# A change to a kernel

A Trainium2 kernel in raw Bass for eight cores. Each change is traced through the code before it is run; then its result is given, and at the end why.

## The inputs

From the reference program:

~~~python
kernel_name = 'mk_sandwich_d1_jaxref_1024_1348f0'
def setup_inputs(seed: int = 0):
    np.random.seed(seed)
    _w = jnp.asarray
    def _L0_attn_setup():
        import jax, jax.numpy as jnp
        import numpy as np
        H = 16
        D = 64
        W = 256
        def _sliding_window_attn(q, k, v, S):
            B = q.shape[0]
            C = S // W
            qc = q.reshape(B, H, C, W, D)
            def window(x):
                xp = jnp.pad(x, ((0, 0), (0, 0), (W, W), (0, 0)))
                xr = xp.reshape(B, H, C + 2, W, D)
                return jnp.concatenate([xr[:, :, i:i + C] for i in range(3)], axis=3)
            kc, vc = (window(k), window(v))
            i = jnp.arange(W)[:, None]
            j = jnp.arange(3 * W)[None, :]
            band = jnp.abs(j - W - i) <= W
            kpos = jnp.arange(C)[:, None, None] * W + (j - W)[None]
            valid = band[None] & (kpos >= 0) & (kpos < S)
            scores = jnp.einsum('bhcqd,bhckd->bhcqk', qc, kc)
            scores = jnp.where(valid[None, None], scores, -jnp.inf)
            probs = jax.nn.softmax(scores, axis=-1)
            out = jnp.einsum('bhcqk,bhckd->bhcqd', probs, vc)
            return out.reshape(B, H, S, D)
        key = jax.random.key(seed)
        ks = jax.random.split(key, 7)
        B, S, E = (2, 4096, 1024)
        init = lambda k, shape: jax.random.normal(k, shape, jnp.float32) * 0.02
        return {'hidden_states': jax.random.normal(ks[0], (B, S, E), jnp.float32), 'Wq': init(ks[1], (E, E)), 'bq': init(ks[2], (E,)), 'Wk': init(ks[3], (E, E)), 'bk': init(ks[4], (E,)), 'Wv': init(ks[5], (E, E)), 'bv': init(ks[6], (E,))}
    _L0_attn_in = _L0_attn_setup()
    def _L0_ffn_setup():
        import jax, jax.numpy as jnp
        import numpy as np
        HIDDEN = 1024
        INTER = 4096
        key = jax.random.key(seed)
        k1, k2, k3, k4, k5 = jax.random.split(key, 5)
        hidden_states = jax.random.normal(k1, (4, 2048, HIDDEN), dtype=jnp.float32)
        W1 = jax.random.normal(k2, (HIDDEN, INTER), dtype=jnp.float32) * (1.0 / np.sqrt(HIDDEN))
        b1 = jax.random.normal(k3, (INTER,), dtype=jnp.float32) * 0.02
        W2 = jax.random.normal(k4, (INTER, HIDDEN), dtype=jnp.float32) * (1.0 / np.sqrt(INTER))
        b2 = jax.random.normal(k5, (HIDDEN,), dtype=jnp.float32) * 0.02
        return {'hidden_states': hidden_states, 'W1': W1, 'b1': b1, 'W2': W2, 'b2': b2}
    _L0_ffn_in = _L0_ffn_setup()
    _d = {
        "L0_attn_hidden_states": _L0_attn_in["hidden_states"],
        "L0_attn_Wq": _L0_attn_in["Wq"],
        "L0_attn_bq": _L0_attn_in["bq"],
        "L0_attn_Wk": _L0_attn_in["Wk"],
        "L0_attn_bk": _L0_attn_in["bk"],
        "L0_attn_Wv": _L0_attn_in["Wv"],
        "L0_attn_bv": _L0_attn_in["bv"],
        "L0_ffn_W1": _L0_ffn_in["W1"],
        "L0_ffn_b1": _L0_ffn_in["b1"],
        "L0_ffn_W2": _L0_ffn_in["W2"],
        "L0_ffn_b2": _L0_ffn_in["b2"],
    }
    _x0 = _d["L0_attn_hidden_states"]
    _d["L0_attn_hidden_states"] = jax.random.normal(jax.random.fold_in(jax.random.key(seed), 1), (4, 8192, 1024), dtype=_x0.dtype)
    del _x0
    return _d
~~~

## The kernel

This version passes the check below. Parts that the changes do not touch are left out, as marked.

~~~python
import numpy as np
import ml_dtypes
import concourse.bass as bass
import concourse.mybir as mybir
from concourse.bass_utils import run_bass_kernel_spmd
F32 = mybir.dt.float32
BF16 = mybir.dt.bfloat16
AX = mybir.AxisListType.X
ALU = mybir.AluOpType
ACT = mybir.ActivationFunctionType
E = 1024
H = 16
D = 64
SEQ = 8192
TOK = 4096
HT = TOK + 256
FIRST = 2
NKT = FIRST + HT // 128
NGRP = NKT // 4
NQUAD = TOK // 512
NU = NQUAD * 8
RING = 8
VRING = 12
VW = H * 65
EPS = 1e-5
INTER = 4096
NST = TOK // 512
ARENA = 16512
PAIR_OF = {3: 0, 4: 1, 2: 2, 7: 2, 0: 3, 5: 3, 1: 4, 6: 4}
PAIR_TILES = {0: (3,), 1: (4,), 2: (2, 7), 3: (0, 5), 4: (1, 6)}
MASKED = {0: (384, 512, 0), 1: (0, 128, 128), 2: (256, 512, 0), 3: (0, 256, 0), 4: (128, 384, 0)}
def q_range(t):
    return max(0, t - 4), min(3, t)
def first_key(g, i):
    return max(i, FIRST - 4 * g)
def q_tiles(g):
    return [q for q in range(4 * g - 2, 4 * g + 2) if 0 <= q < 4 * NQUAD]
def ring_runs(tile, n):
    out = []
    done = 0
    while done < n:
        slot = (tile + done) % RING
        run = min(n - done, RING - slot)
        out.append((done * 128, slot * 128, run * 128))
        done += run
    return out
def tiles_of(g):
    return range(max(FIRST, 4 * g), 4 * g + 4)
def halves(name):
    return [("pj", name, 0), ("pj", name, 1)]
def kq(g, c):
    return halves(("k", g, c)) + (halves(("q", g, c)) if q_tiles(g) else [])
def vee(g, half):
    return [p for t in tiles_of(g) for p in halves(("v", t, half))]
BATCHES = [(2, 2), (4, 2), (6, 2)] + [(4 * g, 4) for g in range(2, NGRP)]
BATCH_OF = {t: n for n, (t0, m) in enumerate(BATCHES) for t in range(t0, t0 + m)}
def norm(n):
    t0, m = BATCHES[n]
    tiles = range(t0, t0 + m)
    return ([(kind, t) for t in tiles for kind in ("l0", "l1")] + [("rs", n), ("nm", n)] +
            [(kind, t) for t in tiles for kind in ("ap", "tr")])
def turned(n):
    t0, m = BATCHES[n]
    return [("pt", t, half) for t in range(t0, t0 + m) for half in range(2)]
def prelude():
    return (norm(0) + turned(0) + norm(1) + kq(0, 0) + kq(0, 1) + turned(1) + norm(2) +
            kq(0, 2) + turned(2) + kq(1, 0) + kq(1, 1))
PREP = ("a0", "a1", "am", "ax", "b0", "b1", "bn", "st")
def slot_order():
    first, last = -7, 5 * (NU - 1) + 11
    extra = {s: [] for s in range(first, last)}
    def spread(parts, s0, s1):
        for i, part in enumerate(parts):
            extra[s0 + i * (s1 - s0) // len(parts)].append(part)
    spread(kq(1, 2) + vee(0, 0) + kq(0, 3) + kq(1, 3) + vee(1, 0), -7, 6)
    late = vee(0, 1) + vee(1, 1)
    parts = []
    for c in range(4, 8):
        parts += kq(0, c) + kq(1, c) + late[len(late) * (c - 4) // 8 * 2:len(late) * (c - 3) // 8 * 2]
    spread(parts, 6, 25)
    spread(vee(2, 0) + vee(2, 1), 26, 43)
    for i in range(4):
        extra[-6 + i] += [("l0", 8 + i), ("l1", 8 + i)]
        extra[2 * i].append(("ap", 8 + i))
        extra[3 + 2 * i].append(("tr", 8 + i))
    extra[-2] += [("rs", BATCH_OF[8]), ("nm", BATCH_OF[8])]
    for w in range(NQUAD):
        s0 = 40 * w
        for c in range(8):
            if w > 0:
                k0, k1, q0, q1 = kq(w + 1, c)
                for i, part in enumerate((k0, k1, q0, q1)):
                    extra[s0 + 5 * c - 14 + i].append(part)
        g = w + 2
        if w > 0 and g < NGRP:
            parts = vee(g, 0) + vee(g, 1)
            for i in range(8):
                extra[s0 + 5 + 5 * i].append(parts[2 * i])
                extra[s0 + 6 + 5 * i].insert(0, parts[2 * i + 1])
            lead = 10 if w > 1 else 0
            for i in range(4):
                t = 4 * g + i
                extra[s0 - lead - 26 + 5 * i].append(("l0", t))
                extra[s0 - lead - 25 + 5 * i].append(("l1", t))
                extra[s0 - lead - 9 + 2 * i].append(("ap", t))
                extra[s0 - lead - 7 + 2 * i].append(("tr", t))
            extra[s0 - lead - 10] += [("rs", BATCH_OF[4 * g]), ("nm", BATCH_OF[4 * g])]
    for k in range(4):
        s0 = 245 + 14 * k
        extra[s0 - 2].append(("ld", 0, k))
        for i, step in enumerate(PREP):
            extra[s0 + 4 + (3 * i + 1) // 2].append((step, 0, k))
    for i in range(16):
        extra[50 + 11 * i].append(("cast", i % 2 + 1, i // 2))
    for s, piece in ((270, 6), (273, 7), (288, 4), (290, 5), (292, 0), (294, 2), (308, 1), (309, 3)):
        extra[s].append(("w1", piece))
    for s, piece in ((303, 0), (304, 2), (322, 1), (322, 3)):
        extra[s].append(("w2l", piece))
    spread([p for ci in H_EARLY for p in halves(("h", 0, ci))], 305, last)
    order = []
    for s in range(first, last):
        u, p = divmod(s + 7, 5)
        if u < NU:
            order.append(("S", u, p))
        u, p = divmod(s, 5)
        if 0 <= u < NU:
            order.append(("T", u, p))
        u, r = divmod(s - 7, 5)
        if 0 <= u < NU and r < 4:
            order += [("PV", u, 2 * r), ("PV", u, 2 * r + 1)]
        if s % 5 == 3 and (s + 2) // 5 < NU:
            order.append(("mT", (s + 2) // 5))
        order += extra[s]
    return order
H_EARLY = [24, 25, 26, 27, 28, 29, 30, 31, 16, 17, 18, 19]
H_FIRST = H_EARLY + [20, 21, 22, 23] + [4 * k + i for k in (0, 2, 1, 3) for i in range(4)]
W2_FIRST = [4 * k + i for k in (0, 2, 1, 3, 4, 5, 6, 7) for i in range(4)]
def ffn_order():
    order = []
    for s in range(NST):
        if s > 0:
            order.append(("f1", s - 1, 3))
        for i, ci in enumerate(H_FIRST if s == 0 else range(32)):
            if i >= len(H_EARLY) or s > 0:
                order.append(("h", s, ci))
            if s > 0 and i == 1:
                order.append(("f2", s - 1, 3))
            step_of, m = (i - len(H_EARLY), 5) if s == 0 else (i, 8)
            if s + 1 < NST and step_of >= 0:
                k, r = divmod(step_of, m)
                if r == 0:
                    order.append(("ld", s + 1, k))
                if r == m // 2:
                    order += [(step, s + 1, k) for step in PREP[:4]]
                if r == m - 1:
                    order += [(step, s + 1, k) for step in PREP[4:]]
        if s + 1 < NST:
            order.append(("xt", s + 1))
        for tt in range(4):
            order.append(("w2", s, tt))
            if tt < 3 or s + 1 == NST:
                order += [("f1", s, tt), ("f2", s, tt)]
    return order
def build_program():
    nc = bass.Bass("TRN2", target_bir_lowering=False)
    x_d = nc.dram_tensor("x", [HT, E], F32, kind="ExternalInput")
    wk_d = nc.dram_tensor("wk", [8, 128, E], F32, kind="ExternalInput")
    wq_d = nc.dram_tensor("wq", [8, 128, E], F32, kind="ExternalInput")
    wv_d = nc.dram_tensor("wv", [2, 128, 4096], F32, kind="ExternalInput")
    w1_d = nc.dram_tensor("w1", [8, 128, 4096], F32, kind="ExternalInput")
    w2_d = nc.dram_tensor("w2", [8, 128, 4096], F32, kind="ExternalInput")
    bq_d = nc.dram_tensor("bq", [128, 8], F32, kind="ExternalInput")
    bk_d = nc.dram_tensor("bk", [128, 8], F32, kind="ExternalInput")
    b1_d = nc.dram_tensor("b1", [128, 32], F32, kind="ExternalInput")
    bv_d = nc.dram_tensor("bv", [128, E], F32, kind="ExternalInput")
    b2_d = nc.dram_tensor("b2", [128, E], F32, kind="ExternalInput")
    masks_d = nc.dram_tensor("masks", [128, 512], BF16, kind="ExternalInput")
    ident_d = nc.dram_tensor("ident", [128, 128], BF16, kind="ExternalInput")
    o_d = nc.dram_tensor("o", [TOK, E], F32, kind="ExternalOutput")
    ctx_d = nc.dram_tensor("ctx", [TOK, E], F32, kind="Internal")
    x2_d = nc.dram_tensor("x2", [TOK, E], F32, kind="Internal")
    w1b_d = nc.dram_tensor("w1b", [8, 128, 4096], BF16, kind="Internal")
    w2b_d = nc.dram_tensor("w2b", [8, 128, 4096], BF16, kind="Internal")
    top = ARENA
    def place(name, shape, dtype, at=None):
        nonlocal top
        size = shape[1] * (4 if dtype == F32 else 2)
        if at is None:
            at = top
            top += (size + 31) // 32 * 32
        return nc.alloc_sbuf_tensor_at(name, shape, dtype, offset=at)
    ident = place("ident_sb", [128, 128], BF16)
    ones = place("ones_sb", [128, 128], BF16)
    masks = place("masks_sb", [128, 512], BF16)
    bk = place("bk_sb", [128, 8], F32)
    bq = place("bq_sb", [128, 8], F32)
    bqs = place("bqs_sb", [128, 8], F32)
    b1 = place("b1_sb", [128, 32], F32)
    b2 = place("b2_sb", [128, E], F32)
    eps = place("eps_sb", [128, 1], F32)
    st = place("st_sb", [128, 48], F32)
    mv = place("mv_sb", [128, 8], F32)
    lv = place("lv_sb", [128, 4], F32)
    rs = place("rs_sb", [128, 4], F32)
    nm = place("nm_sb", [128, 4], F32)
    neg = place("neg_sb", [128, 48], F32)
    rl = place("rl_sb", [128, 8], F32)
    pst = place("pst_sb", [128, 36], F32)
    pmv = place("pmv_sb", [128, 6], F32)
    plv = place("plv_sb", [128, 3], F32)
    prs = place("prs_sb", [128, 3], F32)
    pnm = place("pnm_sb", [128, 3], F32)
    nma = place("nma_sb", [128, 32], F32)
    fnm = place("fnm_sb", [128, 2], F32)
    r1 = top
    r2 = r1 + 65536
    rh = r2 + 49152
    r3 = rh + 16384
    r4 = r3 + 32768
    r5 = r4 + 28672
    assert r5 + 12288 <= nc.sbuf_usable_end
    wk = place("wk_sb", [128, 8192], BF16, r1)
    wq = place("wq_sb", [128, 8192], BF16, r1 + 16384)
    wv = place("wv_sb", [128, 8192], BF16, r1 + 32768)
    xnT = [place(f"xnT_sb{i}", [128, 4096], BF16, at) for i, at in enumerate((r1 + 49152, r1 + 57344, rh))]
    kT = place("kT_sb", [128, 8 * RING * 128], BF16, r2)
    qT = place("qT_sb", [128, 8 * RING * 128], BF16, r2 + 16384)
    pT = [place("pT_sb0", [128, 5120], BF16, r2 + 32768), place("pT_sb1", [128, 5120], BF16, r5)]
    cx = [place(f"cx_sb{i}", [128, 512], F32, r2 + 43008 + 2048 * i) for i in range(3)]
    xe = [place(f"xe_sb{i}", [128, E], F32, r2 + 32768 + 4096 * i) for i in range(4)]
    v_sb = place("v_sb", [128, VRING * VW], BF16, r3)
    bv = place("bv_sb", [128, E], F32, r3 + 24960)
    mT = [place(f"mT_sb{i}", [128, 512], BF16, r3 + 29056 + 1024 * i) for i in range(2)]
    x_sb = [place(f"x_sb{i}", [128, E], F32, r4 + 4096 * i) for i in range(4)]
    xn = [place(f"xn_sb{i}", [128, E], BF16, r4 + 16384 + 2048 * i) for i in range(4)]
    mh = [place(f"mh_sb{i}", [128, 512], BF16, r5 + 10240 + 1024 * i) for i in range(2)]
    w1 = place("w1_sb", [128, 32768], BF16, r1)
    w2a = place("w2a_sb", [128, 24576], BF16, r2)
    w2b = place("w2b_sb", [128, 8192], BF16, r3 + 16384)
    ha = place("ha_sb", [128, 8192], BF16, rh)
    hb = place("hb_sb", [128, 8192], BF16, r3)
    x2 = [place(f"x2_sb{i}", [128, E], F32, r4 + 4096 * i) for i in range(2)]
    cl = place("cl_sb", [128, E], F32, r4 + 8192)
    xn2 = [place(f"xn2_sb{i}", [128, E], BF16, r4 + 12288 + 2048 * i) for i in range(4)]
    x2T = place("x2T_sb", [128, 4096], BF16, r4 + 20480)
    f_sb = [place(f"f_sb{i}", [128, E], F32, r5 + 4096 * i) for i in range(2)]
    xo = place("xo_sb", [128, E], F32, r5 + 8192)
    def x_of(t):
        return xe[t - 4] if 4 <= t < 8 else x_sb[t % 4]
    def h_of(ci):
        return hb[:, ci * 512:ci * 512 + 512] if ci < 16 else ha[:, (ci - 16) * 512:(ci - 15) * 512]
    def w2_of(ic):
        return w2a[:, ic * 1024:ic * 1024 + 1024] if ic < 24 else w2b[:, (ic - 24) * 1024:(ic - 23) * 1024]
    ps = nc.alloc_psum_tensor("ps", [128, 4096], F32)
    ps_S = ps[:, 0:1024]
    ps_T = ps[:, 1024:2048]
    ps_V = [ps[:, 2048 + 512 * i:2048 + 512 * i + 260] for i in range(2)]
    ps_J = [ps[:, 3072 + 512 * i:3584 + 512 * i] for i in range(2)]
    ps_h = [ps[:, 512 * i:512 * (i + 1)] for i in range(4)]
    ps_f = [ps[:, 2048 + 1024 * i:3072 + 1024 * i] for i in range(2)]
    sem = nc.alloc_semaphore
    s_const = sem("const_loaded")
    s_wk = [sem(f"wk_loaded{c}") for c in range(8)]
    s_wq = [sem(f"wq_loaded{c}") for c in range(8)]
    s_wv = [sem(f"wv_loaded{c}") for c in range(2)]
    s_set = sem("constants_set")
    s_x = [sem(f"x_loaded{i}") for i in range(4)]
    s_xe = [sem(f"x_early_loaded{i}") for i in range(4)]
# ... lines 269 to 323 left out
    pre = prelude()
    order = pre + slot_order()
    forder = ffn_order()
    use, filled, emptied = {}, {}, {}
    n_a = n_v = 0
    for it in order:
        name = it[1] if it[0] == "pj" else it if it[0] == "mT" else None
        if name is None:
            continue
        if name not in use:
            use[name] = len(use)
        if it[0] == "mT" or it[2] == 1:
            filled[name] = len(filled) + 1
            if name[0] == "v":
# ... lines 338 to 348 left out
    h_user = {n: name for name, n in h_no.items()}
    h_last = {s: max(n for it, n in h_no.items() if it[1] == s) + 1 for s in range(NST)}
    def pair_no(u, p):
        return 5 * u + p + 1
    def prep_no(s, k):
        return 4 * s + k
    def turned_x(g):
        return [(s_ta, 4 * g + 2), (s_tv, 4 * g + 2)] if g < 2 else [
            (s_xt[g % 3][i], 16 * (g // 3 + g % 3 // 2)) for i in range(4)]
    def turn_view(t, half):
        g, i = divmod(t, 4)
        return xnT[g][:].rearrange("p (c t) -> p c t", c=8)[:, 4 * half:4 * half + 4, 128 * i:128 * i + 128]
    def turn_bank(t, half):
        n = t % 2 * 2 + half
        return ps[:, 512 * n:512 * n + 512]
    def x_loaded(t):
        if 4 <= t < 8:
            return s_xe[t - 4], 16
        return s_x[t % 4], 16 * max(1, t // 4 - (1 if t % 4 < FIRST else 0))
    def tensor_program(pe):
        pe.wait_ge(s_const, 16 * 5)
        pe.wait_ge(s_set, 5)
        for it in order:
            kind = it[0]
            if kind == "S":
# ... lines 374 to 485 left out
                                       wv[:, hv * 4096 + e8 * 512:hv * 4096 + e8 * 512 + 512],
                                       start=(e8 == 0), stop=(e8 == 7))
                    else:
                        w = wk if name[0] == "k" else wq
                        c = name[2]
                        qts = q_tiles(g)
                        a = (qts[0] - 4 * g + 2) * 128 if name[0] == "q" else (tiles_of(g)[0] - 4 * g) * 128
                        m = 128 * len(qts if name[0] == "q" else tiles_of(g))
                        mm = pe.matmul(out[:, 0:m], w[:, c * 1024 + e8 * 128:c * 1024 + e8 * 128 + 128],
                                       xnT[g % 3][:, e8 * 512 + a:e8 * 512 + a + m],
                                       start=(e8 == 0), stop=(e8 == 7))
                    if e8 == 0 and n >= 2:
                        mm._wait_ge(*emptied[user[n - 2]])
                if half == 1:
                    mm.then_inc(s_pj, 1)
        pe.wait_ge(s_ex, 5 * NU)
        pe.wait_ge(s_mx, 5 * NU)
        for it in forder:
            kind, s = it[0], it[1]
            if kind == "h":
                ci = it[2]
                n = h_no[it]
                if s == 0 and ci % 4 == 0:
                    pe.wait_ge(s_w1[ci // 4], 16)
                if s > 0 and ci == 0:
                    pe.wait_ge(s_x2t, 64 * (s + 1))
                for e8 in range(8):
                    mm = pe.matmul(ps_h[n % 4], w1[:, ci * 1024 + e8 * 128:ci * 1024 + e8 * 128 + 128],
                                   x2T[:, e8 * 512:e8 * 512 + 512], start=(e8 == 0), stop=(e8 == 7))
                    if e8 == 0 and n >= 4:
                        mm._wait_ge(*h_done[h_user[n - 4]])
                mm.then_inc(s_h, 1)
            elif kind == "w2":
                tt = it[2]
                n = 4 * s + tt
                if n == 0:
                    pe.wait_ge(s_cx, 2 * NU)
                if n == 1:
                    pe.wait_ge(s_ja, n_a)
                    pe.wait_ge(s_jv, n_v)
                if n >= 2:
                    pe.wait_ge(s_f0, n - 1)
                ics = W2_FIRST if s == 0 else range(32)
                for i, ic in enumerate(ics):
                    if n == 0 and i % 4 == 0:
                        pe.wait_ge(s_w2[ic // 4], 16)
                    for eh in range(2):
                        mm = pe.matmul(ps_f[n % 2][:, 512 * eh:512 * eh + 512],
                                       h_of(ic)[:, tt * 128:tt * 128 + 128],
                                       w2_of(ic)[:, eh * 512:eh * 512 + 512],
                                       start=(i == 0), stop=(i == 31))
                        if tt == 0 and eh == 0:
                            mm._wait_ge(*h_done[("h", s, ic)])
                mm.then_inc(s_w, 1)
    def vector_program(v):
        v.memset(ones[:], 1.0).then_inc(s_set, 1)
        v.memset(eps[:], EPS).then_inc(s_set, 1)
        v.memset(mh[0][:], 0.0).then_inc(s_set, 1)
        v.memset(mh[1][:], 0.0).then_inc(s_set, 1)
        v.memset(v_sb[:].rearrange("p (s d) -> p s d", d=65)[:, :, 64:65], 1.0).then_inc(s_set, 1)
        def prepare(it):
            kind, s, k = it
            n = prep_no(s, k)
            xt = x2[n % 2]
            if kind == "a0":
                v.bn_stats(pst[:, 0:6], cl[:, 0:512])._wait_ge(s_cl, 16 * (n + 1)).then_inc(s_p1, 1)
            elif kind == "a1":
                v.bn_stats(pst[:, 6:12], cl[:, 512:1024])._wait_ge(s_cl, 16 * (n + 1)).then_inc(s_p1, 1)
                v.bn_aggr(pmv[:, 0:2], pst[:, 0:12])._wait_ge(s_p1, 4 * n + 2).then_inc(s_p2, 1)
            elif kind == "am":
                v.scalar_tensor_tensor(nma[:, n:n + 1], pmv[:, 0:1], -1.0, prs[:, 0:1],
                                       op0=ALU.mult, op1=ALU.mult)._wait_ge(s_p4, 2 * n + 1).then_inc(s_p5, 1)
            elif kind == "ax":
                v.wait_ge(s_x2[n % 2], 16 * (n // 2 + 1))
                v.scalar_tensor_tensor(xt[:], cl[:], prs[:, 0:1], xt[:],
                                       op0=ALU.mult, op1=ALU.add)._wait_ge(s_p4, 2 * n + 1).then_inc(s_xa, 1)
            elif kind == "b0":
                v.bn_stats(pst[:, 12:18], xt[:, 0:512])._wait_ge(s_xa, n + 1).then_inc(s_p1, 1)
            elif kind == "b1":
                v.bn_stats(pst[:, 18:24], xt[:, 512:1024])._wait_ge(s_xa, n + 1).then_inc(s_p1, 1)
                v.bn_aggr(pmv[:, 2:4], pst[:, 12:24])._wait_ge(s_p1, 4 * n + 4).then_inc(s_p2, 1)
            elif kind == "bn":
                v.scalar_tensor_tensor(pnm[:, 1:2], pmv[:, 2:3], -1.0, prs[:, 1:2],
                                       op0=ALU.mult, op1=ALU.mult)._wait_ge(s_p4, 2 * n + 2).then_inc(s_p5, 1)
        for it in order:
            kind = it[0]
            if kind == "l0":
                t = it[1]
                i = t % 4
                if t >= 6:
                    v.wait_ge(s_mv, t - 5)
                v.bn_stats(st[:, 12 * i:12 * i + 6], x_of(t)[:, 0:512])._wait_ge(*x_loaded(t)).then_inc(s_ln, 1)
            elif kind == "l1":
                t = it[1]
                i = t % 4
                v.bn_stats(st[:, 12 * i + 6:12 * i + 12], x_of(t)[:, 512:1024])._wait_ge(*x_loaded(t)).then_inc(s_ln, 1)
                if t >= 6:
                    v.wait_ge(s_ap, t - 5)
                v.bn_aggr(mv[:, 2 * i:2 * i + 2], st[:, 12 * i:12 * i + 12])._wait_ge(
                    s_ln, 2 * t - 2).then_inc(s_mv, 1)
            elif kind == "nm":
                n = it[1]
                t0, m = BATCHES[n]
                i = t0 % 4
                v.scalar_tensor_tensor(nm[:, i:i + m], mv[:].rearrange("p (i two) -> p i two", two=2)[:, i:i + m, 0],
                                       -1.0, rs[:, i:i + m], op0=ALU.mult, op1=ALU.mult)._wait_ge(
                    s_rs, n + 1).then_inc(s_nm, 1)
                if n == 1:
                    v.tensor_scalar_mul(bqs[:], bq[:], 0.125)._wait_ge(s_const, 16 * 5).then_inc(s_set, 1)
            elif kind == "pt" and it[2] == 1:
                t = it[1]
                v.tensor_copy(turn_view(t, 1), turn_bank(t, 1).rearrange("p (c t) -> p c t", c=4))._wait_ge(
                    s_pt, 2 * t - 2).then_inc(s_tv, 1)
            elif kind == "S":
                u, p = it[1], it[2]
                g = u // 8
                nb = neg[:, 24 * (u % 2):24 * (u % 2) + 24]
                if p < 4:
                    n = 128 * (4 - first_key(g, p) + p)
                    v.reduce_max(nb[:, 2 * p:2 * p + 2], ps_S.rearrange("p (h k) -> p h k", h=2)[:, :, 0:n],
                                 axis=AX, negate=True)._wait_ge(s_S, pair_no(u, p)).then_inc(s_mx, 1)
                else:
                    v.reduce_max(nb[:, 8:16].rearrange("p (q h) -> p h q", h=2),
                                 ps_S.rearrange("p (h q k) -> p h q k", h=2, q=4),
                                 axis=AX, negate=True)._wait_ge(s_S, pair_no(u, p)).then_inc(s_mx, 1)
                    v.tensor_tensor(nb[:, 16:24], nb[:, 0:8], nb[:, 8:16], op=ALU.min)._wait_ge(
                        s_mx, pair_no(u, p)).then_inc(s_neg, 1)
                    view = mh[u % 2][:].rearrange("p (q h c) -> p q h c", q=4, h=2)
                    both = nb[:, 16:24].rearrange("p (q h) -> p q h", h=2)
                    v.tensor_copy(view[:, :, :, 0], both)._wait_ge(s_neg, u + 1).then_inc(s_mh, 1)
                    v.scalar_tensor_tensor(view[:, :, :, 1], both, 1.0, view[:, :, :, 0], op0=ALU.mult,
                                           op1=ALU.subtract)._wait_ge(s_mh, 2 * u + 1).then_inc(s_mh, 1)
            elif kind == "PV" and it[2] % 4 == 3:
                u, hd = it[1], it[2] // 4
                n = 2 * u + hd
                pv = ps_V[hd].rearrange("p (q d) -> p q d", d=65)
                r4_ = rl[:, 4 * hd:4 * hd + 4]
                if n >= 2:
                    v.wait_ge(s_cx, n - 1)
                v.reciprocal(r4_, pv[:, :, 64])._wait_ge(s_PV, 8 * u + 4 * hd + 4).then_inc(s_rl, 1)
                if hd == 0 and u >= 3:
                    v.wait_ge(s_cd[u % 3], 16 * (u // 3))
                v.tensor_tensor(cx[u % 3][:].rearrange("p (q d) -> p q d", d=128)[:, :, 64 * hd:64 * hd + 64],
                                pv[:, :, 0:64], r4_.unsqueeze(2).to_broadcast([128, 4, 64]),
                                op=ALU.mult)._wait_ge(s_rl, n + 1).then_inc(s_cx, 1)
            elif kind == "pj" and it[2] == 1 and it[1][0] == "v":
                name = it[1]
                t, hv = name[1], name[2]
                if t == FIRST and hv == 0:
                    v.wait_ge(s_bv, 16)
                slot = v_sb[:, t % VRING * VW:t % VRING * VW + VW]
                v.tensor_tensor(slot[:, 520 * hv:520 * hv + 520].rearrange("p (h d) -> p h d", d=65)[:, :, 0:64],
                                ps_J[use[name] % 2].rearrange("p (h d) -> p h d", d=64),
                                bv[:, 512 * hv:512 * hv + 512].rearrange("p (h d) -> p h d", d=64),
                                op=ALU.add)._wait_ge(s_pj, filled[name]).then_inc(s_jv, 1)
            elif kind in PREP:
                prepare(it)
        v.wait_ge(s_PV, 8 * NU)
        v.wait_ge(s_b2, 16)
        for it in forder:
            kind, s = it[0], it[1]
            if kind in PREP:
                prepare(it)
            elif kind == "h" and h_no[it] % 2:
                ci = it[2]
                n = h_no[it]
                v.tensor_scalar(h_of(ci), ps_h[n % 4], b1[:, ci:ci + 1], 0.0,
                                op0=ALU.add, op1=ALU.max)._wait_ge(s_h, n + 1).then_inc(s_hv, 1)
            elif kind == "f1":
                n = 4 * s + it[2]
                f = f_sb[n % 2]
                if n >= 2:
                    v.wait_ge(s_out[n % 2], 16 * (n // 2))
                v.tensor_tensor(f[:], ps_f[n % 2], b2[:], op=ALU.add)._wait_ge(s_w, n + 1).then_inc(s_f0, 1)
                v.bn_stats(pst[:, 24:30], f[:, 0:512])._wait_ge(s_f0, n + 1).then_inc(s_f1, 1)
                v.bn_stats(pst[:, 30:36], f[:, 512:1024]).then_inc(s_f1, 1)
                v.bn_aggr(pmv[:, 4:6], pst[:, 24:36])._wait_ge(s_f1, 2 * n + 2).then_inc(s_f2, 1)
            elif kind == "f2":
                n = 4 * s + it[2]
                f = f_sb[n % 2]
                v.scalar_tensor_tensor(pnm[:, 2:3], pmv[:, 4:5], -1.0, prs[:, 2:3],
                                       op0=ALU.mult, op1=ALU.mult)._wait_ge(s_f4, n + 1).then_inc(s_f5, 1)
                v.tensor_tensor(fnm[:, n % 2:n % 2 + 1], pnm[:, 2:3], nma[:, n:n + 1], op=ALU.add)._wait_ge(
                    s_f5, 2 * n + 1).then_inc(s_f5, 1)
                v.scalar_tensor_tensor(f[:], f[:], prs[:, 2:3], xo[:], op0=ALU.mult, op1=ALU.add)._wait_ge(
                    s_xo, 16 * (n + 1)).then_inc(s_f6, 1)
    def scalar_program(a):
        a.wait_ge(s_set, 2)
        def prepare(it):
            kind, s, k = it
            n = prep_no(s, k)
            if kind in ("a1", "b1"):
                i = 0 if kind == "a1" else 1
                m = 2 * n + i
                a.activation(plv[:, i:i + 1], pmv[:, 2 * i + 1:2 * i + 2], ACT.Ln, bias=eps[:, 0:1])._wait_ge(
                    s_p2, m + 1).then_inc(s_p3, 1)
                a.activation(prs[:, i:i + 1], plv[:, i:i + 1], ACT.Exp, scale=-0.5)._wait_ge(
                    s_p3, m + 1).then_inc(s_p4, 1)
            elif kind == "bn":
                if s > 1:
                    a.wait_ge(s_x2t, 64 * s)
                a.activation(xn2[k][:], x2[n % 2][:], ACT.Identity, bias=pnm[:, 1:2], scale=prs[:, 1:2])._wait_ge(
                    s_p5, 2 * n + 2).then_inc(s_xb, 1)
        for it in order:
            kind = it[0]
            if kind == "rs":
                n = it[1]
                t0, m = BATCHES[n]
                i = t0 % 4
                a.activation(lv[:, i:i + m], mv[:].rearrange("p (i two) -> p i two", two=2)[:, i:i + m, 1], ACT.Ln,
                             bias=eps[:, 0:1])._wait_ge(s_mv, t0 + m - 2).then_inc(s_lv, 1)
                a.activation(rs[:, i:i + m], lv[:, i:i + m], ACT.Exp, scale=-0.5)._wait_ge(
                    s_lv, n + 1).then_inc(s_rs, 1)
            elif kind == "ap":
                t = it[1]
                i = t % 4
                if 6 <= t < 12:
                    a.wait_ge(s_pt, 2 * (t - 4) - 2)
                elif t >= 12:
                    a.wait_ge(*turned_x(t // 4 - 1)[i])
                a.activation(xn[i][:], x_of(t)[:], ACT.Identity, bias=nm[:, i:i + 1], scale=rs[:, i:i + 1])._wait_ge(
                    s_nm, BATCH_OF[t] + 1).then_inc(s_ap, 1)
            elif kind == "pt" and it[2] == 0:
                t = it[1]
                a.copy(turn_view(t, 0), turn_bank(t, 0).rearrange("p (c t) -> p c t", c=4))._wait_ge(
                    s_pt, 2 * t - 3).then_inc(s_ta, 1)
            elif kind == "mT":
                u = it[1]
                a.copy(mT[u % 2][:], ps_J[use[it] % 2])._wait_ge(s_pj, filled[it]).then_inc(s_ja, 1)
            elif kind == "T":
                u, p = it[1], it[2]
                if p == 0 and u >= 2:
                    a.wait_ge(s_PV, 8 * (u - 1))
                a.activation(pT[u % 2][:, 1024 * p:1024 * p + 1024], ps_T, ACT.Exp)._wait_ge(
                    s_T, pair_no(u, p)).then_inc(s_ex, 1)
            elif kind == "pj" and it[2] == 1 and it[1][0] in ("k", "q"):
                name = it[1]
                g, c = name[1], name[2]
                out = ps_J[use[name] % 2]
                if name == ("k", 0, 0):
                    a.wait_ge(s_const, 16 * 5)
                    a.wait_ge(s_set, 6)
                if name[0] == "k":
                    t0, m = tiles_of(g)[0], 128 * len(tiles_of(g))
                    ks = (c * RING + t0 % RING) * 128
                    a.activation(kT[:, ks:ks + m], out[:, 0:m], ACT.Identity, bias=bk[:, c:c + 1])._wait_ge(
                        s_pj, filled[name]).then_inc(s_ja, 1)
                else:
                    qts = q_tiles(g)
                    a.wait_ge(s_pj, filled[name])
                    runs = ring_runs(qts[0], len(qts))
                    for col, qs, m in runs:
                        ev = a.activation(qT[:, c * RING * 128 + qs:c * RING * 128 + qs + m], out[:, col:col + m],
                                          ACT.Identity, bias=bqs[:, c:c + 1], scale=0.125)
                    ev.then_inc(s_ja, 1)
            elif kind == "pj" and it[2] == 1 and it[1][0] == "h":
                name = it[1]
                ci = name[2]
                a.activation(h_of(ci), ps_J[use[name] % 2], ACT.Relu, bias=b1[:, ci:ci + 1])._wait_ge(
                    s_pj, filled[name]).then_inc(s_ja, 1)
            elif kind in PREP:
                prepare(it)
        a.wait_ge(s_PV, 8 * NU)
        for it in forder:
            kind, s = it[0], it[1]
            if kind in PREP:
                prepare(it)
            elif kind == "h" and h_no[it] % 2 == 0:
                ci = it[2]
                n = h_no[it]
                a.activation(h_of(ci), ps_h[n % 4], ACT.Relu, bias=b1[:, ci:ci + 1])._wait_ge(
                    s_h, n + 1).then_inc(s_ha, 1)
            elif kind == "f2":
                n = 4 * s + it[2]
                a.activation(plv[:, 2:3], pmv[:, 5:6], ACT.Ln, bias=eps[:, 0:1])._wait_ge(s_f2, n + 1).then_inc(s_f3, 1)
                a.activation(prs[:, 2:3], plv[:, 2:3], ACT.Exp, scale=-0.5)._wait_ge(s_f3, n + 1).then_inc(s_f4, 1)
                a.wait_ge(s_f5, 2 * n + 2)
                a.activation(f_sb[n % 2][:], f_sb[n % 2][:], ACT.Identity, bias=fnm[:, n % 2:n % 2 + 1])._wait_ge(
                    s_f6, n + 1).then_inc(s_f7, 1)
    def pool_program(g):
        def load_kq(c):
            g.dma_start(wk[:, 1024 * c:1024 * c + 1024], wk_d[c, :, :]).then_inc(s_wk[c], 16)
            g.dma_start(wq[:, 1024 * c:1024 * c + 1024], wq_d[c, :, :]).then_inc(s_wq[c], 16)
        def load_v(c):
            g.dma_start(wv[:, 4096 * c:4096 * c + 4096], wv_d[c, :, :]).then_inc(s_wv[c], 16)
        load_kq(0)
        for i in range(2, 4):
            g.wait_ge(s_x[i], 16)
        load_kq(1)
        load_kq(2)
        for i in range(4):
            g.wait_ge(s_xe[i], 16)
        load_v(0)
        load_kq(3)
        load_kq(4)
        load_v(1)
        for c in range(5, 8):
            load_kq(c)
        g.wait_ge(s_const, 16 * 5)
        w1_free = [("k", 8, 3), ("k", 8, 7), ("q", 8, 3), ("q", 8, 7), ("v", NKT - 1, 0), ("v", NKT - 1, 1),
                   ("q", 6, 7), ("q", 7, 7)]
        w2_free = {0: 59, 2: 59, 1: 63, 3: 63}
        for it in order:
            if it[0] == "T":
                u, p = it[1], it[2]
                a, b, m = MASKED[p]
                part = pT[u % 2][:, 1024 * p:1024 * p + 1024].rearrange("p (h q) -> p h q", h=2)[:, :, a:b]
                mask = masks[:].rearrange("p (h q) -> p h q", h=2)[:, :, m:m + b - a]
                g.tensor_tensor(part, part, mask, op=ALU.mult)._wait_ge(s_ex, pair_no(u, p)).then_inc(s_mk, 1)
            elif it[0] == "cast":
                k = it[2]
                src, dst, done = (w1_d, w1b_d, s_c1) if it[1] == 1 else (w2_d, w2b_d, s_c2)
                g.dma_start(dst[k, :, :], src[k, :, :]).then_inc(done[k], 16)
            elif it[0] == "w1":
                k = it[1]
                g.wait_ge(s_c1[k], 16)
                g.wait_ge(s_pj, filled[w1_free[k]])
                g.dma_start(w1[:, 4096 * k:4096 * k + 4096], w1b_d[k, :, :]).then_inc(s_w1[k], 16)
            elif it[0] == "w2l":
                k = it[1]
                g.wait_ge(s_c2[k], 16)
                g.wait_ge(s_T, pair_no(w2_free[k], 4))
                g.dma_start(w2a[:, 4096 * k:4096 * k + 4096], w2b_d[k, :, :]).then_inc(s_w2[k], 16)
        for k in range(4, 8):
            g.wait_ge(s_c2[k], 16)
        g.wait_ge(s_PV, 8 * NU)
        g.dma_start(w2a[:, 16384:20480], w2b_d[4, :, :]).then_inc(s_w2[4], 16)
        g.dma_start(w2b[:, 0:4096], w2b_d[6, :, :]).then_inc(s_w2[6], 16)
        g.dma_start(w2b[:, 4096:8192], w2b_d[7, :, :]).then_inc(s_w2[7], 16)
        for i in range(3):
            g.wait_ge(s_cd[i], 16 * ((NU - 1 - i) // 3 + 1))
        g.dma_start(w2a[:, 20480:24576], w2b_d[5, :, :]).then_inc(s_w2[5], 16)
    def sync_program(sp):
        def load_x(t):
            sp.dma_start(x_of(t)[:], x_d[128 * (t - FIRST):128 * (t - FIRST) + 128, :]).then_inc(x_loaded(t)[0], 16)
        for t in range(FIRST, 4):
            load_x(t)
        for dst, src in ((bk, bk_d), (bq, bq_d), (ident, ident_d), (masks, masks_d), (b1, b1_d)):
            sp.dma_start(dst[:], src[:, :]).then_inc(s_const, 16)
        for t in range(4, 10):
            load_x(t)
        def load(s, k):
            n = prep_no(s, k)
            if n == 0:
                sp.wait_ge(s_ap, NKT - FIRST)
                for g in range(NGRP - 3, NGRP):
                    for need in turned_x(g):
                        sp.wait_ge(*need)
# ... lines 834 to 843 left out
        def save(s, k):
            n = prep_no(s, k)
            sp.dma_start(x2_d[128 * n:128 * n + 128, :], x2[n % 2][:])._wait_ge(s_xa, n + 1).then_inc(s_xs[n % 2], 16)
        def turn(s, k):
            n = prep_no(s, k)
            sp.dma_start_transpose(x2T[:].rearrange("p (c t) -> p c t", c=8)[:, :, 128 * k:128 * k + 128],
                                   xn2[k][:])._wait_ge(s_xb, n + 1).then_inc(s_x2t, 16)
        for it in order:
            kind = it[0]
            if kind == "tr":
# ... lines 854 to 870 left out
            elif kind == "PV" and it[2] == 7:
                u = it[1]
                g, j = divmod(u, 8)
                sp.dma_start(ctx_d[512 * g:512 * g + 512, 128 * j:128 * j + 128].rearrange("(q p) c -> p q c", p=128),
                             cx[u % 3][:].rearrange("p (q c) -> p q c", q=4))._wait_ge(
                    s_cx, 2 * u + 2).then_inc(s_cd[u % 3], 16)
            elif kind == "ld":
                load(it[1], it[2])
            elif kind == "st":
                save(it[1], it[2])
                turn(it[1], it[2])
        for it in forder:
            kind, s = it[0], it[1]
            if kind == "ld":
                load(s, it[2])
            elif kind == "st":
# ... lines 887 to 904 left out
        for i in range(2):
            sp.wait_ge(s_out[i], 16 * 2 * NST)
    with nc.Block() as block:
        block.sync(sync_program)
# ... lines 909 to 913 left out
_NC_CACHE = {}
def _get_nc():
    if "nc" not in _NC_CACHE:
        _NC_CACHE["nc"] = build_program()
    return _NC_CACHE["nc"]
def _blocks(w, n_out):
    rows, cols = w.shape
    return np.ascontiguousarray(
        w.reshape(rows // 128, 128, cols // n_out, n_out).transpose(2, 1, 0, 3).reshape(cols // n_out, 128, -1))
def kernel(L0_attn_hidden_states, L0_attn_Wq, L0_attn_bq, L0_attn_Wk, L0_attn_bk,
# ... lines 924 to 941 left out
    for c in range(8):
        b, h = c // 2, c % 2
        xs = np.ascontiguousarray(x[b, :HT] if h == 0 else x[b, SEQ - HT:][::-1])
        in_maps.append({
            "x": xs, "wq": wq_l, "wk": wk_l, "wv": wv_l, "w1": w1_l, "w2": w2_l,
            "bq": bq_l, "bk": bk_l, "bv": bv_l, "b1": b1_l, "b2": b2_l,
            "masks": masks, "ident": ident,
        })
# ... lines 950 to 958 left out
~~~

## The check

Each version is built for the chip and then run in the instruction-level simulator with its race detector on. The run must end, and the outputs must be finite and agree with the reference within bounds. A version can fail by a data race, a semaphore race, a deadlock, NaN or inf, wrong values, a read of memory that it has not written, or a refusal by the build. The simulator fills memory that was never written with NaN and refuses most reads of bytes that still belong to an earlier tile. The race detector takes semaphore waits and drains, with what follows from them, as order. Queue order serves between TensorE's matmuls and transposes, except in the row-tile case below; on another engine it does not order a compute instruction's write after an earlier compute instruction's read, whatever the distance. It also counts as data races, when nothing orders them, two engines on one PSUM bank and 32-partition quadrant, reads included; two matmuls from different row tiles of one tiling mode into one bank and quadrant; and two Pool instructions in which different Q7 cores both read or both write the same 16 partitions, the cores being counted from each operand's start partition. A wait on an engine's compute instruction covers its earlier compute instructions. Most reads of SBUF or PSUM bytes last written under another tensor's name are refused, padding included.

## Change 1, to the kernel above

~~~diff
--- before.py
+++ after.py
@@ -78,7 +78,6 @@
     for c in range(4, 8):
         parts += kq(0, c) + kq(1, c) + late[len(late) * (c - 4) // 8 * 2:len(late) * (c - 3) // 8 * 2]
     spread(parts, 6, 25)
-    spread(vee(2, 0) + vee(2, 1), 26, 43)
     for i in range(4):
         extra[-6 + i] += [("l0", 8 + i), ("l1", 8 + i)]
         extra[2 * i].append(("ap", 8 + i))
@@ -105,6 +104,9 @@
                 extra[s0 - lead - 9 + 2 * i].append(("ap", t))
                 extra[s0 - lead - 7 + 2 * i].append(("tr", t))
             extra[s0 - lead - 10] += [("rs", BATCH_OF[4 * g]), ("nm", BATCH_OF[4 * g])]
+    whole = vee(2, 0) + vee(2, 1)
+    for i, s in enumerate((27, 29, 30, 32, 34, 35, 37, 39)):
+        extra[s] += whole[2 * i:2 * i + 2]
     for k in range(4):
         s0 = 245 + 14 * k
         extra[s0 - 2].append(("ld", 0, k))
@@ -112,6 +114,7 @@
             extra[s0 + 4 + (3 * i + 1) // 2].append((step, 0, k))
     for i in range(16):
         extra[50 + 11 * i].append(("cast", i % 2 + 1, i // 2))
+    extra[311].append(("ld", 1, 0))
     for s, piece in ((270, 6), (273, 7), (288, 4), (290, 5), (292, 0), (294, 2), (308, 1), (309, 3)):
         extra[s].append(("w1", piece))
     for s, piece in ((303, 0), (304, 2), (322, 1), (322, 3)):
@@ -128,9 +131,9 @@
         u, r = divmod(s - 7, 5)
         if 0 <= u < NU and r < 4:
             order += [("PV", u, 2 * r), ("PV", u, 2 * r + 1)]
+        order += extra[s]
         if s % 5 == 3 and (s + 2) // 5 < NU:
             order.append(("mT", (s + 2) // 5))
-        order += extra[s]
     return order
 H_EARLY = [24, 25, 26, 27, 28, 29, 30, 31, 16, 17, 18, 19]
 H_FIRST = H_EARLY + [20, 21, 22, 23] + [4 * k + i for k in (0, 2, 1, 3) for i in range(4)]
@@ -148,10 +151,10 @@
             step_of, m = (i - len(H_EARLY), 5) if s == 0 else (i, 8)
             if s + 1 < NST and step_of >= 0:
                 k, r = divmod(step_of, m)
-                if r == 0:
-                    order.append(("ld", s + 1, k))
                 if r == m // 2:
                     order += [(step, s + 1, k) for step in PREP[:4]]
+                    if k < 3 or s + 2 < NST:
+                        order.append(("ld", s + 1 + (k + 1) // 4, (k + 1) % 4))
                 if r == m - 1:
                     order += [(step, s + 1, k) for step in PREP[4:]]
         if s + 1 < NST:
@@ -590,8 +593,6 @@
                 v.scalar_tensor_tensor(nm[:, i:i + m], mv[:].rearrange("p (i two) -> p i two", two=2)[:, i:i + m, 0],
                                        -1.0, rs[:, i:i + m], op0=ALU.mult, op1=ALU.mult)._wait_ge(
                     s_rs, n + 1).then_inc(s_nm, 1)
-                if n == 1:
-                    v.tensor_scalar_mul(bqs[:], bq[:], 0.125)._wait_ge(s_const, 16 * 5).then_inc(s_set, 1)
             elif kind == "pt" and it[2] == 1:
                 t = it[1]
                 v.tensor_copy(turn_view(t, 1), turn_bank(t, 1).rearrange("p (c t) -> p c t", c=4))._wait_ge(
@@ -723,7 +724,8 @@
                 g, c = name[1], name[2]
                 out = ps_J[use[name] % 2]
                 if name == ("k", 0, 0):
-                    a.wait_ge(s_const, 16 * 5)
+                    a.activation(bqs[:], bq[:], ACT.Copy, scale=0.125)._wait_ge(s_const, 16 * 5).then_inc(s_set, 1)
+                if name == ("q", 0, 0):
                     a.wait_ge(s_set, 6)
                 if name[0] == "k":
                     t0, m = tiles_of(g)[0], 128 * len(tiles_of(g))
~~~

### Trace

1. The diff, in order.
 - `slot_order`: the `spread(vee(2, 0) + vee(2, 1), 26, 43)` goes. The same 16 parts (tiles 8..11, two halves) now go in pairs to slots 27, 29, 30, 32, 34, 35, 37, 39, appended after the `w` loop. This touches `ps_J`, `s_pj`, `s_jv`, `use`, `filled`, `emptied`.
 - `extra[311]` gains `("ld", 1, 0)`: `cl`, `x2[0]`, `s_cl`, `s_x2[0]`.
 - `order += extra[s]` moves ahead of the `mT` append: `ps_J` numbering.
 - `ffn_order`: `ld` moves from r == 0 to just after `PREP[:4]` of the preceding block.
 - Vector loses the `bqs` multiply. ScalarE gains an `ACT.Copy` with scale 0.125 at `("k", 0, 0)`, and the wait for `s_set` 6 moves to `("q", 0, 0)`.

2. Group 2 projections. For w = 1, `s0 + 5*c - 14 + i` puts k0, k1, q0, q1 of `kq(2, 0)` at 26, 27, 28, 29, of c = 1 at 31..34, and of c = 2 at 36..39. The new pairs are appended later, so slot 27 is k1, v half 0, v half 1; 29 is q1, then v; 30 is v alone; 32 is k1, v; 34 is q1, v; 35 is v; 37 is k1, v; 39 is q1, v. No v pair falls inside an open k or q pair, so among these projections a group closes before the next opens. Sixteen parts over eight slots take all of `whole`.

3. Are the v rows ready for their readers? Quad 1 starts at u = 8, and its first PV stands at s = 47. The last v pair is at 39, earlier than before. Tiles 8..11 take ring slots 8..11, their first use. Group 2's transposes stand at slots 3, 5, 7, 9, ahead of 26. The first reader of `xnT[2]` changes from v of tile 8 to k(2, 0) at 26. The TensorE lines that wait for `turned_x(g)` are in the part left out (374 to 485), so the shape of that guard is not visible; nothing printed shows it bound to v.

4. `mT` after `extra`. Can a bank be reopened before it is emptied? A middle case: s = 28 holds q0 of `kq(2, 0)`, use n. `mT(6)` is then use n+1, on the other bank, and waits for use n-1, the v pair of slot 27, whose evacuation stands earlier. At 29 q1 closes n, and only then does the v pair open n+2, waiting for n's ScalarE copy at that q1. Slot 3 of the first spread holds i = 19 (half 1) and i = 20 (half 0 of the next v); `mT(1)` follows, then i = 21 closes it in slot 4 before i = 22 opens use n+2. From w = 2 on, residues mod 5 are v0; v1, k0; k1; q0, mT; q1: the same pattern. `filled` and the counters come from the same list that every engine walks, so they are renumbered together.

5. Edges of that move. `-7 % 5` is 3, so `("mT", -1)` is in the list, in both versions; it now follows both halves of k(1, 2), since i = 0 and 1 land in slot -7. It touches the zeroed `mh[1]` and nothing uses its copy as a result. At the end `mT(62)` and `mT(63)` sit at 308 and 313 among the h projections, which run strictly half after half. `T(u, 0)` is at 5u and `mT(u)` at 5u-2, still ahead; `S(u, 4)` at 5u-3 still precedes `mT(u)`. Every dependency of the `mT` items points to an earlier item of one list, so no cycle arises here.

6. `ld`, coverage. Stage s = 0 runs m = 5: at r = 2 of k = 0, 1, 2 it adds ld(1, 1), (1, 2), (1, 3), and at k = 3 ld(2, 0). `extra[311]` supplies ld(1, 0). Stage s = 1 supplies (2, 1..3) and (3, 0). Stage s = 6 has k = 3 with s+2 = 8 = `NST`, so nothing past (7, 3). Each n from 4 to 31 is loaded once, in ascending order, as `s_cl >= 16 * (n + 1)` requires.

7. `ld`, hazards. `cl` is a single buffer: load n+1 must follow `ax` of n, and `ax` is in `PREP[:4]`, placed before the new ld. `x2[(n+1) % 2]` must be free of n-1's `bn` and save, which stand earlier. Could the waits inside `load`, partly left out, demand `bn` or `st` of n and so hang the sync queue, which now meets ld(n+1) before `st` of n? In the slot phase ld(0, k+1) is at `s0 + 12`, while `bn` is at `s0 + 13` and `st` at `s0 + 15`. That printed order passes, and it has the same relation of ld to `bn` and `st`. For ld(1, 0) at 311, `st` of (0, 3) is at 302, an easier case. Context rows of quad 1 were issued for u = 8..15, far earlier; ld(2, 0) in stage 0 reads quad 2, also long issued. Sync then blocks only until `ax`, and Vector's way to it needs only earlier sync items.

8. `bqs` on ScalarE: legality. `bq` and `bqs` are fp32 SBUF `[128, 8]`; the function computes `func(scale * in + bias)` by the Trainium skill's ScalarE page, so Copy with 0.125 gives bq/8. Copy is in every table set by that page.

9. Semaphore race on `s_set`? The sixth increment now comes from another engine than the first five, and TensorE waits for 5. If ScalarE could increment while Vector had done four, that wait would pass early. ScalarE reaches `("k", 0, 0)` after `turned(0)`, where `a.copy(turn_view(t, 0), ...)` waits `s_pt >= 1`. TensorE raises `s_pt` only after its opening `pe.wait_ge(s_set, 5)`. So the sixth increment follows the 5-wait and, with it, all five memsets. ScalarE's own wait for 2 is its first line. The wait for 6 needs all six increments. Closed by `s_pt`.

10. Read after write of `bqs`: q(0, 0) comes after k(0, 0) in `kq(0, 0)`, and `a.wait_ge(s_set, 6)` precedes its evacuation, so completion is awaited. `bk` is read by the k evacuation, behind the Copy that carries the `s_const` wait in ScalarE's in-order queue.

11. The removed Vector line took a wait for `s_const` with it. What did Vector rely on it for? `b1[:, ci:ci + 1]` in the `tensor_scalar` of the h items. Those wait `s_h`, raised by TensorE after `pe.wait_ge(s_const, 16 * 5)`, so the load is ordered through TensorE. `bv` and `b2` have `s_bv` and `s_b2`. No other Vector read of the five constants is printed.

12. Weighing. No printed line yields a fault. The riskiest new access is ScalarE's increment of `s_set`, closed by the chain from `pe.wait_ge(s_set, 5)` through `s_pt`; next is the earlier `ld`, supported by the slot-phase order. The remaining doubt is the unseen guard on `xnT[2]` for k(2, 0) and the unseen waits in `load`. The forecast is a pass.

Verdict before the run: it passes the check (chance of passing: 85 in 100).

### Result

The version passed the check. It also gave the right result on a Trainium2 chip.

## Why change 1 passed

A near version deadlocked:

~~~text
DeadlockException: Deadlock detected!
simulate(): machine quiescent with 21 timeline(s) still parked — deadlock:
  core 0 I-147: parked on SemWait { wait: SyncWait { sync_type: semaphore, id: 163, ant_name: Some("ctx_scaled"), wait_mode: sem_ge_imm, wait_value: Some(10), wait_reg: None }, receive_overhead_ns: 0 }
  core 0 I-14984: parked on SemWait { wait: SyncWait { sync_type: semaphore, id: 154, ant_name: Some("scores_filled"), wait_mode: sem_ge_imm, wait_value: Some(37), wait_reg: None }, receive_overhead_ns: 7 }
[cut]
~~~

From that version to this one:

~~~diff
--- before.py
+++ after.py
@@ -79,5 +79,4 @@
         parts += kq(0, c) + kq(1, c) + late[len(late) * (c - 4) // 8 * 2:len(late) * (c - 3) // 8 * 2]
     spread(parts, 6, 25)
-    spread(vee(2, 0) + vee(2, 1), 26, 43)
     for i in range(4):
         extra[-6 + i] += [("l0", 8 + i), ("l1", 8 + i)]
@@ -106,4 +105,7 @@
                 extra[s0 - lead - 7 + 2 * i].append(("tr", t))
             extra[s0 - lead - 10] += [("rs", BATCH_OF[4 * g]), ("nm", BATCH_OF[4 * g])]
+    whole = vee(2, 0) + vee(2, 1)
+    for i, s in enumerate((27, 29, 30, 32, 34, 35, 37, 39)):
+        extra[s] += whole[2 * i:2 * i + 2]
     for k in range(4):
         s0 = 245 + 14 * k
~~~

Projections and `mT` items take turns in the two `ps_J` banks: use n waits for `emptied` of use n-2, a wait that is printed for the projections and left out for `mT`. The rule that follows: no use may open while the use two before it, the last one on its bank, still needs a later TensorE item to close.

The riskiest place is slot 28, where `order += extra[s]` now precedes `("mT", 6)`. In the near version, `spread(vee(2, 0) + vee(2, 1), 26, 43)` puts part i in slot 26+i, ahead of the k and q parts. Slot 28 then opens a v half and q0 of `kq(2, 0)`, filling both banks, and `mT(6)` follows. It needs the v bank, whose closing half stands in slot 29 behind it in TensorE's program.

The message fits. `scores_filled` 37 is likely `pair_no(7, 1)`, the first item of slot 29. `ctx_scaled` 10 is likely the sync wait `2 * u + 2` for u = 4, whose `("PV", 4, 7)` stands in slot 30. The parked TensorE instruction is not printed.

Here `extra[s] += whole[2 * i:2 * i + 2]` adds both halves together at slots 27, 29, 30, 32, 34, 35, 37, 39. None is 28, 33 or 38, so only q0 is open at each `mT`. The kernel before the change kept the spread safely because `mT` preceded `extra[s]`.

The trace in hindsight. The forecast was right. Steps 2 and 4 decided it: each v pair opens and closes within one slot, and at slot 28 only q0 is open when `mT(6)` starts.

Step 4's check of slot 3 recounts correctly: i = 19 and 20 fall there, and i = 21 and 22 in slot 4. Step 7's slots 12, 13 and 15 past `s0`, and 302 for the last `st`, also hold.

Step 3 on the guard of `xnT[2]`, step 5 on what `mT(-1)` reads and step 7 on the waits inside `load` rested on left-out lines. The pass settles the first and third doubts for the checker's run, and the chip gave the right result.

To carry over. When one item is moved behind others in a shared issue list with two rotating banks, list the groups still open at that slot: a group must not open while the last group on its bank has its closing part later in the same TensorE program.
